# A change to a kernel

A Trainium2 kernel in Tile for eight cores. Each change is traced through the code before it is run; then its result is given, and at the end why.

## The inputs

From the reference program:

~~~python
kernel_name = 'mk_macaron_d1_jaxref_r2_a0cfcf'
_drawn_inputs = setup_float32
def setup_float32(seed: int=0):
    np.random.seed(seed)
    _w = jnp.asarray
    def _L0_attn_setup():
        import jax, jax.numpy as jnp
        import numpy as np
        import math
        B, T, E = (1, 1024, 512)
        H = 16
        D = E // H
        L = 64
        key = jax.random.key(0)
        ks = jax.random.split(key, 7)
        s = lambda fan: 1.0 / math.sqrt(fan)
        return {'hidden_states': jax.random.normal(ks[0], (B, T, E), dtype=jnp.float32), 'Wq': jax.random.normal(ks[1], (E, E), dtype=jnp.float32) * s(E), 'Wk_down': jax.random.normal(ks[2], (L, E), dtype=jnp.float32) * s(E), 'Wv_down': jax.random.normal(ks[3], (L, E), dtype=jnp.float32) * s(E), 'q_to_latent': jax.random.normal(ks[4], (H, D, L), dtype=jnp.float32) * s(D), 'v_up': jax.random.normal(ks[5], (H, L, D), dtype=jnp.float32) * s(L), 'Wout': jax.random.normal(ks[6], (E, E), dtype=jnp.float32) * s(E)}
    _L0_attn_in = _L0_attn_setup()
    def _L0_ffn_setup():
        import jax, jax.numpy as jnp
        import numpy as np
        CAPACITY_RATIO = 0.75
        key = jax.random.key(0)
        k1, k2, k3 = jax.random.split(key, 3)
        B, L, D = (4, 4096, 512)
        x = jax.random.normal(k1, (B, L, D), dtype=jnp.float32)
        w_router = jax.random.normal(k2, (D,), dtype=jnp.float32) * 0.02
        w_block = jax.random.normal(k3, (D, D), dtype=jnp.float32) * 0.02
        return {'x': x, 'w_router': w_router, 'w_block': w_block}
    _L0_ffn_in = _L0_ffn_setup()
    _d = {'L0_attn_hidden_states': _L0_attn_in['hidden_states'], 'L0_attn_Wq': _L0_attn_in['Wq'], 'L0_attn_Wk_down': _L0_attn_in['Wk_down'], 'L0_attn_Wv_down': _L0_attn_in['Wv_down'], 'L0_attn_q_to_latent': _L0_attn_in['q_to_latent'], 'L0_attn_v_up': _L0_attn_in['v_up'], 'L0_attn_Wout': _L0_attn_in['Wout'], 'L0_ffn_w_router': _L0_ffn_in['w_router'], 'L0_ffn_w_block': _L0_ffn_in['w_block']}
    _x0 = _d['L0_attn_hidden_states']
    _d['L0_attn_hidden_states'] = jax.random.normal(jax.random.fold_in(jax.random.key(0), 1), (8, 1024, 512), dtype=_x0.dtype)
    del _x0
    return _d
def setup_float32(seed=0):
    import zlib
    import numpy as np
    out = dict(_drawn_inputs(seed))
    spreads = {}
    factors = {}
    for name, (base, spread) in spreads.items():
        noise = np.random.default_rng([zlib.crc32(name.encode()), seed]).standard_normal(out[name].shape)
        drawn = base * np.exp(spread * noise) if base else spread * noise
        out[name] = jnp.asarray(drawn.astype(out[name].dtype))
    for name, factor in factors.items():
        out[name] = (out[name] * factor).astype(out[name].dtype)
    return out
def setup_inputs():
    return {k: jnp.asarray(v).astype(jnp.bfloat16) for k, v in setup_float32(0).items()}
~~~

## The kernel

This version passes the check below. Parts that the changes do not touch are left out, as marked.

~~~python
from concourse import bass, mybir
from concourse.libnrt import PhysicalAddress, get_dma_mask_from_physical, logical_to_physical_core_id
F = mybir.dt.float32
B = mybir.dt.bfloat16
AF = mybir.ActivationFunctionType
ALU = mybir.AluOpType
AX = mybir.AxisListType
PSUM = bass.MemoryType.PSUM
ET = mybir.EngineType
T, E, H, D, L = 1024, 512, 16, 32, 64
NT, KT_, NCH, CW = 8, 4, 4, 256
KSEL = 768
WARM0, WARM1 = 2.7, 4200
EPS = 1e-5
def input_shard_spec():
    return {"L0_attn_hidden_states": (("core_a", "core_b", "hbm"), None, None)}
# ... lines 17 to 23 stand in the diff
    LAT = {"PE": 0.2, "ACT": 0.17, "DVE": 0.15, "POOL": 0.15, "SP": 2.2}
    SLOTS = {"ms": 2, "cx": 1, "lg3": 1, "lg2": 1, "s": 5}
    SWITCH = 0.108
    HOLD = {"PE": 0.25, "ACT": 0.6, "DVE": 0.8, "POOL": 0.6, "SP": 0.3}
    def __init__(self):
        self.ops, self.ready_keys, self.by_key = [], {}, {}
    def ext(self, key, t):
        self.ready_keys[key] = t
    phase = 0
    last = "lg_62"
    def op(self, eng, cost, fn, r=(), w=(), alloc=None, free=None, prio=0.0, mode=0, cols=0, ph=None):
        ph = self.phase if ph is None else ph
        r = list(r) + (["X"] if ph else []) + (["Y"] if ph == 2 else [])
        o = dict(eng=eng, ph=ph, cost=cost, fn=fn, r=list(r), w=list(w), alloc=alloc, free=list(free or ()), prio=prio, mode=mode, id=len(self.ops), cols=cols)
# ... lines 38 to 41 left out
    def run(self, dummy=None, warm=3900, between=None):
# ... lines 43 to 60 left out
        for o in ops:
            for f in o["free"]:
                freers.setdefault(f, []).append(o["id"])
        tag_of = {o["alloc"][1]: o["alloc"][0] for o in ops if o["alloc"]}
        slots = {t: [0.0] * n for t, n in self.SLOTS.items()}
# ... lines 66 to 70 left out
        for o in ops:
            if nleft[o["id"]] == 0:
                cand[o["eng"]].add(o["id"])
# ... lines 74 to 77 left out
        while done < len(ops):
            best = None
            for e, t in eng_t.items():
                cs = []
                for i in cand[e]:
                    o = ops[i]
                    s = max(t, rt[i])
                    if o["alloc"]:
                        av = slots[o["alloc"][0]]
# ... lines 87 to 116 left out
            if e == "PE":
# ... lines 118 to 120 left out
                hist.append((s, o["cols"]))
# ... lines 122 to 135 left out
            if o["alloc"]:
                slots[o["alloc"][0]].remove(min(slots[o["alloc"][0]]))
            for f in o["free"]:
# ... lines 139 to 156 left out
    def op(self, eng, cost, fn, **kw):
        fn()
def kernel(tc, ins, outs):
    nc = tc.nc
    V, S, G, PE, SP = nc.vector, nc.scalar, nc.gpsimd, nc.tensor, nc.sync
# ... lines 162 to 164 left out
    with tc.tile_pool(name="cst", bufs=1) as cst:
        wk_cm = tc.tile_pool(name="wk", bufs=2, reuse_waits="tile")
        wk = wk_cm.__enter__()
        psM_cm = tc.tile_pool(name="psM", bufs=1, space=PSUM, reuse_waits="tile")
        psM = psM_cm.__enter__()
# ... lines 170 to 175 left out
        S.dma_start(out=wcol[:, :, 0], in_=ins["L0_ffn_w_router"][:].rearrange("(k p) -> p k", p=128))
# ... lines 177 to 183 left out
        wow = cst.tile([128, 4, 2], B, name="wow")
        xw = cst.tile([128, 2, 2], F, name="xw")
# ... lines 186 to 207 left out
        S.activation(out=dum[:], in_=mhalf[:, 0:1], func=AF.Gelu_apprx_tanh)
        wc = cst.tile([128, KT_, E], B, name="wc")
# ... lines 210 to 212 left out
        woT = cst.tile([128, 4, E], B, name="woT")
        x1 = [cst.tile([128, E], F, name=f"x1_{i}") for i in range(NT)]
# ... lines 215 to 228 left out
        yu = [cst.tile([128, 2, E], B, name=f"yu{c}") for c in range(NCH)]
# ... lines 230 to 233 left out
        tiles = {}
        cxb = psM.tile([128, 512], F, name="cxb", tag="cx")
        cxv = cxb[:, 0:264].rearrange("p (a j d) -> p a j d", a=2, j=4)
        sc = Sched()
        mine = dl
        def mm(n, N):
            return n * max(N / 1950.0, 0.026)
        def dps(N):
            return 0.07 + 1.04e-3 * N
# ... lines 243 to 251 left out
        def pt(pool, shape, dt, key, tag, bufs=None):
            kw = {} if bufs is None else {"bufs": bufs}
            tiles[key] = pool.tile(shape, dt, name=key, tag=tag, **kw)
            return tiles[key]
# ... lines 256 to 290 left out
        def f():
            wu = pt(ps, [128, 512], F, "wu", "s")
            for r in range(27):
                PE.matmul(wu[:, 0:128], lhsT=ones[:], rhs=ones[:], start=True, stop=True)
            dm = cxb[:, 264:504]
            PE.matmul(dm, lhsT=zeros[:, 0:128], rhs=zeros[:], start=True, stop=True)
# ... lines 297 to 299 left out
        for i2 in range(4):
            def f(i2=i2):
                tp = pt(ps, [128, 2, KT_, 128], B, f"xtp{i2}", "s")
                for a in range(2):
                    for k in range(KT_):
                        PE.transpose(tp[:, a, k, :], x_sb[i2][:, a, k * 128:(k + 1) * 128], ident[:])
            sc.op("PE", 0.7, f, r=[f"x{i2}"], w=[f"xtp{i2}"], alloc=("s", f"xtp{i2}"), prio=-50 + i2)
            e = "ACT"
            def f(i2=i2, e=e):
                evict(e, xT[i2][:], tiles[f"xtp{i2}"][:])
            sc.op(e, ecost(e, 1024), f, r=[f"xtp{i2}"], w=[f"xT{i2}"], free=[f"xtp{i2}"], prio=-50 + i2)
            for a in range(2):
                i = i2 * 2 + a
                if i < NBN:
                    def f(i=i):
                        st = su.tile([128, 6], F, name=f"st1_{i}", tag="st", bufs=4)
                        V.bn_stats(out=st[:], in_=x_sb[i // 2][:, i % 2, :])
                        V.bn_aggr(out=mv[:, i, :], in_=st[:])
                    sc.op("DVE", 0.68, f, r=[f"x{i2}"], w=["mvA"], prio=-40 + i)
                else:
                    def f(i=i):
                        jk = su.tile([128, E], B, name=f"jk{i}", tag="jk", bufs=2)
                        S.activation(out=jk[:], in_=x_sb[i // 2][:, i % 2, :], func=AF.Square, accum_out=ssq[:, i:i + 1])
                    sc.op("ACT", 0.62, f, r=[f"x{i2}"], w=["ssq"], prio=-45 + i)
            def f(i2=i2):
                if i2 == 0:
                    scp_alloc()
                for a in range(2):
                    for k in range(KT_):
                        PE.matmul(tiles["scp"][:, i2 * 2 + a, :], lhsT=xT[i2][:, a, k, :], rhs=wcol[:, k, :], start=(k == 0), stop=(k == KT_ - 1))
            sc.op("PE", 0.3, f, r=[f"xT{i2}", "wcol"] + (["sc0"] if i2 else []), w=["scp"] + (["sc0"] if i2 == 0 else []), alloc=("cx", "scp") if i2 == 0 else None, prio=-60)
        def f():
            V.tensor_scalar(out=ve1[:, 0:NBN], in0=mv[:, 0:NBN, 1], scalar1=EPS, scalar2=None, op0=ALU.add)
        sc.op("DVE", 0.07, f, r=["mvA"], w=["ve1a"], prio=-30)
        def f():
            G.tensor_tensor(out=rstd1[:, 0:NBN], in0=ve1[:, 0:NBN], in1=mhalf[:, 0:NBN], op=ALU.pow)
        sc.op("POOL", 1.3, f, r=["ve1a"], w=["rstd1"], prio=-30)
        def f():
            swp = pt(psM, [128, 1], F, "swp", "ms", 2)
            for k in range(KT_):
                PE.matmul(swp[:], lhsT=wcol[:, k, 0:1].to_broadcast([128, 128]), rhs=ones[:, 0:1], start=(k == 0), stop=(k == KT_ - 1))
        sc.op("PE", 0.11, f, r=["wcol"], w=["swp"], alloc=("ms", "swp"), prio=-30)
        sc.op("DVE", 0.07, lambda: V.tensor_copy(out=sumw[:], in_=tiles["swp"][:]), r=["swp"], w=["sumw"], free=["swp"], prio=-30)
        def f():
            V.tensor_scalar(out=tmp1[:], in0=mv[:, :, 0], scalar1=sumw[:, 0:1], scalar2=None, op0=ALU.mult)
            V.tensor_tensor(out=tmp1[:], in0=tiles["scp"][:, :, 0], in1=tmp1[:], op=ALU.subtract)
        sc.op("DVE", 0.28, f, r=["mvA", "sumw", "scp"], w=["tmp1"], free=["scp"], prio=-30)
        sc.op("DVE", 0.1, lambda: V.tensor_tensor(out=s1[:], in0=tmp1[:], in1=rstd1[:], op=ALU.mult), r=["tmp1", "rstd1"], w=["s1"], prio=-30)
        for kk in range(4):
            def f(kk=kk):
                cm = pt(ps, [128, E], F, "cm", "s") if kk == 0 else tiles["cm"]
                PE.matmul(cm[:], lhsT=onem[:], rhs=wb[:, kk, :], start=(kk == 0), stop=(kk == KT_ - 1))
# ... lines 352 to 357 left out
        def wtrans(key, dst, srcs, dep, prio, parts=128):
            def f():
                tq = pt(ps, [parts, E], B, "tw" + key, "s")
                for a in range(4):
                    PE.transpose(tq[:, a * 128:(a + 1) * 128], srcs[a], ident[:])
# ... lines 363 to 366 left out
        wok = ["woT"]
        for h in range(4):
            def f(h=h):
                rp = pt(ps, [128, CW], F, f"rpa{h}", "s")
                for i in range(2):
                    ii = h * 2 + i
                    PE.matmul(rp[:, i * 128:(i + 1) * 128], lhsT=s1[:, ii:ii + 1].to_broadcast([128, 128]), rhs=identf[:], start=True, stop=True)
# ... lines 374 to 376 left out
        for i in range(NT):
            p = -15 if i < 2 else -8
            for kk in range(2):
                def f(i=i, kk=kk):
                    hp = pt(ps, [128, E], F, f"h1_{i}", "s") if kk == 0 else tiles[f"h1_{i}"]
                    for k in (2 * kk, 2 * kk + 1):
                        PE.matmul(hp[:], lhsT=xT[i // 2][:, i % 2, k, :], rhs=wc[:, k, :], start=(k == 0), stop=(k == KT_ - 1))
                sc.op("PE", 0.53, f, r=[f"xT{i // 2}", "wc"] + ([f"h1a{i}"] if kk else []), w=[f"h1{'ab'[kk]}{i}"], alloc=("s", f"h1_{i}") if kk == 0 else None, prio=p + 0.1 * i, cols=1024)
            def f(i=i):
                g = wt([128, E], B, f"g1_{i}", "g1", 8, su)
                S.activation(out=g[:], in_=tiles[f"h1_{i}"][:], func=AF.Gelu_apprx_tanh, scale=rstd1[:, i:i + 1])
            sc.op("ACT", 0.58, f, r=[f"h1b{i}", "rstd1"], w=[f"g1_{i}", "gelus"], free=[f"h1_{i}"], prio=p + 0.1 * i)
        def rank_ops(pref, s_col, srow_, c, pf, pool, prio, need, gcopies):
# ... lines 390 to 412 left out
            def f():
                cnt = pt(psM, [128, 2], F, f"cnt{pref}{c}", "ms", 2)
# ... lines 415 to 419 left out
            sc.op("PE", 0.48, f, r=[f"eq{pref}{c}"] + [f"G{pref}{c}_{j}" for j in range(4)], w=[f"cnt{pref}{c}"], alloc=("ms", f"cnt{pref}{c}"), prio=prio)
        def ffn1_out(c, prio):
# ... lines 422 to 426 left out
            def f():
                V.tensor_scalar(out=a1[:], in0=tiles[f"cnta{c}"][:], scalar1=KSEL - 0.5, scalar2=0.5, op0=ALU.is_lt, op1=ALU.mult)
                V.scalar_tensor_tensor(out=c1[:], in0=a1[:], scalar=0.5, in1=rstd1[:, sl], op0=ALU.subtract, op1=ALU.mult)
                V.tensor_tensor(out=c0[:], in0=c1[:], in1=mv[:, sl, 0], op=ALU.mult)
                V.tensor_scalar(out=c1[:], in0=c1[:], scalar1=-1.0, scalar2=1.0, op0=ALU.mult, op1=ALU.add)
            sc.op("DVE", 0.72, f, r=[f"cnta{c}", "rstd1"], w=[f"a1{c}"], free=[f"cnta{c}"], prio=prio)
            for a in range(2):
                i = 2 * c + a
                e = "DVE" if c == 0 else "POOL"
                def f(a=a, i=i, e=e):
                    y = wt([128, E], F, f"y1_{i}", "y1", 2, su)
                    (V if e == "DVE" else G).tensor_scalar(out=y[:], in0=x_sb[c][:, a, :], scalar1=c1[:, a:a + 1], scalar2=c0[:, a:a + 1], op0=ALU.mult, op1=ALU.add)
                sc.op(e, 0.4 if e == "DVE" else 0.75, f, r=[f"a1{c}"], w=[f"y{i}"], prio=prio)
                def f(a=a, i=i):
                    V.scalar_tensor_tensor(out=x1[i][:], in0=tiles[f"g1_{i}"][:], scalar=a1[:, a:a + 1], in1=tiles[f"y1_{i}"][:], op0=ALU.mult, op1=ALU.add)
                sc.op("DVE", 0.66, f, r=[f"y{i}", f"g1_{i}"], w=[f"x1_{i}"], prio=prio)
        def stat_ops(key, c, ap, dep, prio):
            for j in range(2):
                def f(j=j):
                    st = wt([128, 2, 6], F, f"bs{key}{c}", "bs", 4)
                    V.bn_stats(out=st[:, j, :], in_=ap(j))
                sc.op("DVE", 0.61, f, r=dep(j), w=[f"bs{key}{c}{j}"], prio=prio)
            def f():
                mv_ = wt([128, 2, 2], F, f"mv{key}{c}", "mv", 4)
                st = tiles[f"bs{key}{c}"]
                for j in range(2):
                    V.bn_aggr(out=mv_[:, j, :], in_=st[:, j, :])
                ve = wt([128, 2], F, f"ve{key}{c}", "ve", 4)
                V.tensor_scalar(out=ve[:], in0=mv_[:, :, 1], scalar1=EPS, scalar2=None, op0=ALU.add)
            sc.op("DVE", 0.36, f, r=[f"bs{key}{c}0", f"bs{key}{c}1"], w=[f"st{key}{c}0", f"st{key}{c}1"], prio=prio)
            def f():
                rs = wt([128, 2], F, f"rs{key}{c}", "rs", 4)
                G.tensor_tensor(out=rs[:], in0=tiles[f"ve{key}{c}"][:], in1=mhalf[:, 0:2], op=ALU.pow)
            sc.op("POOL", 0.67, f, r=[f"st{key}{c}0", f"st{key}{c}1"], w=[f"rs{key}{c}"], prio=prio)
        def tr_ops(key, src, dep, prio, eng="DVE"):
            if eng == "SP":
                for a in range(2):
                    def f(a=a):
                        xt = wt([128, KT_, 2, 128], B, f"xt{key}", "xtb" if key[0] == "b" else "xt", 4 if key[0] == "b" else 3)
                        SP.dma_start_transpose(out=xt[:, :, a, :], in_=src()[:, a, :])
                    sc.op("SP", 1.17, f, r=dep(a), w=[f"xt{key}", f"xt{key}{a}"], prio=prio)
                return
            for a in range(2):
                def f(a=a):
                    tp = pt(psM, [128, KT_, 128], B, f"tp{key}{a}", "ms", 2)
                    for k in range(KT_):
                        PE.transpose(tp[:, k, :], src()[:, a, k * 128:(k + 1) * 128], ident[:])
                sc.op("PE", 0.27, f, r=dep(a), w=[f"tp{key}{a}"], alloc=("ms", f"tp{key}{a}"), prio=prio, cols=512)
                def f(a=a):
                    xt = wt([128, KT_, 2, 128], B, f"xt{key}", "xtb" if key[0] == "b" else "xt", 4 if key[0] == "b" else 3)
                    evict(eng, xt[:, :, a, :], tiles[f"tp{key}{a}"][:])
                sc.op(eng, ecost(eng, 512), f, r=[f"tp{key}{a}"], w=[f"xt{key}", f"xt{key}{a}"], free=[f"tp{key}{a}"], prio=prio)
        def qkv(c, prio, eng="DVE", teng="SP"):
            stat_ops("l", c, lambda j: x1[2 * c + j][:], lambda j: [f"x1_{2 * c + j}"], prio)
            for j in range(2):
                def f(j=j):
                    xa = wt([128, 2, E], B, f"xa{c}", "xa", 2)
                    V.tensor_scalar(out=xa[:, j, :], in0=x1[2 * c + j][:], scalar1=tiles[f"mvl{c}"][:, j, 0:1], scalar2=tiles[f"rsl{c}"][:, j:j + 1], op0=ALU.subtract, op1=ALU.mult)
# ... lines 485 to 487 left out
            def f():
                lp = pt(psM, [128, CW], F, f"lp{c}", "ms", 2)
                for k in range(KT_):
                    PE.matmul(lp[:], lhsT=wlT[:, k, :], rhs=xt(k), start=(k == 0), stop=(k == KT_ - 1))
            sc.op("PE", mm(4, 256), f, r=[f"xta{c}", "wlT"], w=[f"lp{c}"], alloc=("ms", f"lp{c}"), prio=prio, cols=1024)
            def f():
                lat = wt([128, CW], B, f"lat{c}", "lat", 2)
                evict("DVE", lat[:], tiles[f"lp{c}"][:])
            sc.op("DVE", dps(256), f, r=[f"lp{c}"], w=[f"lat{c}"], free=[f"lp{c}"], prio=prio)
            for hq in range(2):
                for a in range(2):
                    def f(hq=hq, a=a):
                        qp = pt(psM, [128, 2, CW], F, f"qp{c}{hq}", "ms", 2) if a == 0 else tiles[f"qp{c}{hq}"]
                        q = hq * 2 + a
                        for k in range(KT_):
                            PE.matmul(qp[:, a, :], lhsT=wqT[:, k, q * 128:(q + 1) * 128], rhs=xt(k), start=(k == 0), stop=(k == KT_ - 1))
                    sc.op("PE", mm(4, 256), f, r=[f"xta{c}"] + wqk + ([f"qp{c}{hq}0"] if a else []), w=[f"qp{c}{hq}{a}"], alloc=("ms", f"qp{c}{hq}") if a == 0 else None, prio=prio + hq, cols=1024)
                sc.op("DVE", dps(512), lambda hq=hq: evict("DVE", Qc[c][:, 2 * hq:2 * hq + 2, :], tiles[f"qp{c}{hq}"][:]), r=[f"qp{c}{hq}1"], w=[f"Q{c}_{hq}"], free=[f"qp{c}{hq}"], prio=prio + hq)
                def f(hq=hq):
                    kp = pt(psM, [128, 2, CW], F, f"kp{c}{hq}", "ms", 2)
                    for a in range(2):
                        q = hq * 2 + a
                        PE.matmul(kp[:, a, :], lhsT=q2lT[:, q * 128:(q + 1) * 128], rhs=tiles[f"lat{c}"][0:64, :], start=True, stop=True)
                sc.op("PE", mm(2, 256), f, r=[f"lat{c}", "q2lT"], w=[f"kp{c}{hq}"], alloc=("ms", f"kp{c}{hq}"), prio=prio + hq, cols=256)
                sc.op(eng, ecost(eng, 512), lambda hq=hq: evict(eng, Kc[c][:, 2 * hq:2 * hq + 2, :], tiles[f"kp{c}{hq}"][:]), r=[f"kp{c}{hq}"], w=[f"K{c}_{hq}"], free=[f"kp{c}{hq}"], prio=prio + hq)
            for j in range(2):
                def f(j=j):
                    vp = pt(psM, [128, E], F, f"vp{c}{j}", "ms", 2)
                    PE.matmul(vp[:], lhsT=tiles[f"lat{c}"][64:128, j * 128:(j + 1) * 128], rhs=vup[64:128, :, :].rearrange("p h d -> p (h d)"), start=True, stop=True)
                sc.op("PE", mm(1, 512), f, r=[f"lat{c}", "vup"], w=[f"vp{c}{j}"], alloc=("ms", f"vp{c}{j}"), prio=prio + 1, cols=256)
                sc.op(eng, ecost(eng, 512), lambda j=j: evict(eng, Vt[2 * c + j][:, :, 0:32], tiles[f"vp{c}{j}"][:].rearrange("p (h d) -> p h d", d=32)), r=[f"vp{c}{j}"], w=[f"V{2 * c + j}"], free=[f"vp{c}{j}"], prio=prio + 1)
        def ffn2(c, pf):
            sc.phase = (0, 1, 1, 2)[c]
# ... lines 521 to 534 stand in the diff
            def f():
                wp = pt(psM, [128, 4, 2], F, "wowp", "ms", 2)
                for q in range(4):
                    for k in range(KT_):
                        PE.matmul(wp[:, q, :], lhsT=wo_n[:, k, q * 128:(q + 1) * 128], rhs=wcol[:, k, :], start=(k == 0), stop=(k == KT_ - 1))
            sc.op("PE", 0.45, f, r=["wo_n", "wcol"], w=["wowp"], alloc=("ms", "wowp"), prio=300)
            def f():
                V.tensor_copy(out=wow[:], in_=tiles["wowp"][:])
                V.tensor_scalar(out=nsw[:], in0=sumw[:], scalar1=-1.0 / E, scalar2=None, op0=ALU.mult)
            sc.op("DVE", 0.14, f, r=["wowp", "sumw"], w=["wow", "wo_done"], free=["wowp"], prio=300)
            for j in range(2):
                sc.op("DVE", 0.72, lambda j=j: V.scalar_tensor_tensor(out=dl[3][:, j, :], in0=x1[6 + j][:], scalar=1.0, in1=wbc[:], op0=ALU.mult, op1=ALU.mult, accum_out=xw[:, j, 0:1]), r=[f"x1_{6 + j}"], w=["xw"], prio=560)
            sc.op("DVE", 0.07, lambda: V.tensor_scalar(out=xw[:, :, 1], in0=tiles["mvl3"][:, :, 0], scalar1=float(E), scalar2=None, op0=ALU.mult), r=["stl30", "stl31"], w=["xw"], prio=400)
# ... lines 548 to 554 stand in the diff
                tr_ops(f"c{c}", lambda: tiles[f"cn{c}"], lambda a: [f"cn{c}_{q}" for q in range(4)], prio, "SP")
                cT = lambda: tiles[f"xtc{c}"]
                ck = f"xtc{c}"
            else:
                cT = lambda: wt([128, 4, 2, 128], B, f"cT{c}", "cT", 1)
                ck = f"cT{c}"
                for q in range(4):
                    def f(q=q):
                        tp = ptt([128, 2, 128], B, f"ctp{c}{q}", "ms" if q < 3 else "lg2")
                        for a in range(2):
# ... lines 565 to 589 stand in the diff
                stat_ops("f", c, lambda j: x2()[:, j, :], lambda j: [f"x2_{c}{j}"], prio + 1 * st)
            else:
                A, rawc, mu2, ssq3 = (cst.tile(sh, F, name=n) for sh, n in (([128, 2, 2], "A3"), ([128, 2], "rawc"), ([128, 2], "mu2"), ([128, 2], "ssq3")))
                mvf, vef, rsf = (cst.tile(sh, F, name=n) for sh, n in (([128, 2, 2], "mvf3"), ([128, 2], "vef3"), ([128, 2], "rsf3")))
                tiles["mvf3"], tiles["rsf3"] = mvf, rsf
# ... lines 595 to 604 stand in the diff
                    V.tensor_scalar(out=vef[:], in0=vef[:], scalar1=0.0, scalar2=EPS, op0=ALU.max, op1=ALU.add)
                sc.op("DVE", 0.25, f, r=["ssq3", "mu2"], w=["vef3"], prio=prio + st)
                sc.op("POOL", 0.67, lambda: G.tensor_tensor(out=rsf[:], in0=vef[:], in1=mhalf[:, 0:2], op=ALU.pow), r=["vef3"], w=["rsf3"], prio=prio + st)
                sc.op("DVE", 0.13, lambda: V.scalar_tensor_tensor(out=s2[:, 6:8], in0=rawc[:], scalar=0.5, in1=rsf[:], op0=ALU.mult, op1=ALU.mult), r=["rawc", "rsf3"], w=["s2_3"], prio=prio + st)
                sc.phase = 2
            def f():
                rh = wt([128, 2], F, f"rh{c}", "rh", 2)
                V.tensor_scalar(out=rh[:], in0=tiles[f"rsf{c}"][:], scalar1=0.5, scalar2=None, op0=ALU.mult)
            sc.op("DVE", 0.07, f, r=[f"rsf{c}"], w=[f"rh{c}"], prio=prio + 1.5 * st)
            for j in range(2):
                def f(j=j):
                    xn = wt([128, 2, E], B, f"xn{c}", "xn", 4)
                    V.tensor_scalar(out=xn[:, j, :], in0=x2()[:, j, :], scalar1=tiles[f"mvf{c}"][:, j, 0:1], scalar2=tiles[f"rh{c}"][:, j:j + 1], op0=ALU.subtract, op1=ALU.mult)
                sc.op("DVE", 0.5, f, r=[f"rh{c}"] + ([f"xn{c}0"] if j else []), w=[f"xn{c}{j}"], prio=prio + 2 * st if c < 3 else 695)
            tr_ops(f"b{c}", lambda: tiles[f"xn{c}"], lambda a: [f"xn{c}{a}"], prio + 2 * st if c < 3 else 695, "SP" if c < NCH - 1 else "ACT")
            if c < NCH - 1:
                def f():
                    sp_ = pt(psM, [128, 2, 2], F, f"sp{c}", "ms", 2)
                    for j in range(2):
                        for k in range(KT_):
                            PE.matmul(sp_[:, j, :], lhsT=tiles[f"xtb{c}"][:, k, j, :], rhs=wcol[:, k, :], start=(k == 0), stop=(k == KT_ - 1))
                sc.op("PE", 0.22, f, r=[f"xtb{c}"], w=[f"sp{c}"], alloc=("ms", f"sp{c}"), prio=prio + 2 * st)
                sc.op("DVE", 0.07, lambda: V.tensor_copy(out=s2[:, 2 * c:2 * c + 2], in_=tiles[f"sp{c}"][:, :, 0]), r=[f"sp{c}"], w=[f"s2_{c}"], free=[f"sp{c}"], prio=prio + 2 * st)
            for j in range(2):
                sc.op("POOL" if c < 3 else "DVE", 1.11 if c < 3 else 0.66, lambda j=j: (G if c < 3 else V).tensor_tensor(out=yu[c][:, j, :], in0=x2()[:, j, :], in1=tiles[f"xn{c}"][:, j, :], op=ALU.add), r=[f"xn{c}{j}"], w=[f"yu{c}{j}"], prio=prio + 2 * st if c < 3 else pf + 2)
            ffn2(c, pf)
        sc.op("ACT", 1.4, lambda: S.activation(out=dum[:], in_=mhalf[:, 0:1], func=AF.Exp), r=["gelus"], w=["exptab"], prio=-40)
        psL_box = []
        def psL():
            if not psL_box:
                psS_cm.__exit__(None, None, None)
                psL_cm = tc.tile_pool(name="psL", bufs=1, space=PSUM, reuse_waits="tile")
                psL_box.append((psL_cm, psL_cm.__enter__()))
            return psL_box[0][1]
        slot = 0
        first_slot = {}
        chunks = []
        for c in range(NCH):
# ... lines 643 to 658 left out
        first_slot[NCH] = slot
        left = {}
        started = set()
        def group(c, g, cap, k):
# ... lines 663 to 670 left out
            def f():
                lg = pt(psL(), [128, cap, 512], F, f"lg_{k}", f"lg{cap}")
                for b in range(2):
                    for u, (q, sp, j) in enumerate(g):
                        N = 128 if (dg[u] and b) else CW
# ... lines 676 to 680 left out
            sc.op("PE", 0.27, f, r=sorted(need) + ["exptab"], w=[f"lg_{k}"], alloc=(f"lg{cap}", f"lg_{k}"), prio=k * 10 - (60 if k < 4 else 0), mode=1, cols=n * 128)
            pks = [None] * n
            for ri, (u0, u1, d) in enumerate(runs):
                w = 384 if d else 512
                def f(u0=u0, u1=u1, w=w):
                    p = wt([128, cap, 512], B, f"p_{k}", f"p{cap}", 3)
                    S.activation(out=p[:, u0:u1, :w], in_=tiles[f"lg_{k}"][:, u0:u1, :w], func=AF.Exp, scale=0.125)
                back = [f"av_{k - 6}"] if k >= 6 else []
                sc.op("ACT", 0.051 + 0.833e-3 * (u1 - u0) * w, f, r=[f"lg_{k}"] + back, w=[f"p0_{k}_{ri}"], free=[f"lg_{k}"], prio=k * 10 + ri * 0.1)
                pk = f"p0_{k}_{ri}"
                if d:
                    def f(u0=u0, u1=u1):
                        v = tiles[f"p_{k}"][:, u0:u1, :].rearrange("p n (b w) -> p n b w", w=256)[:, :, :, 0:128]
                        G.affine_select(out=v, in_=v, pattern=[[0, u1 - u0], [0, 2], [1, 128]], compare_op=ALU.is_ge, fill=0.0, base=0, channel_multiplier=-1)
# ... lines 695 to 699 left out
            for qi, q in enumerate(qs):
                us = [(u, sp, j) for u, (q_, sp, j) in enumerate(g) if q_ == q]
                first = (c, q) not in started
                started.add((c, q))
# ... lines 704 to 720 left out
                sc.op("PE", 0.027 * nb, f, r=sorted({pks[u] for u, _, _ in us}) + vs + ([f"cxs{c}{q}"] if not first else []), w=([f"av_{k}"] if qi == len(qs) - 1 else []) + [f"cxd{c}{q}"] + ([f"cxs{c}{q}"] if first else []),
                      alloc=("cx", f"cx{c}_{q}") if first else None, prio=k * 10 + 21, cols=33 * nb)
                if last:
                    def f(q=q):
                        cn = wt([128, 2, E], B, f"cn{c}", "cn", 3)
                        cx = cxv
                        V.reciprocal(out=recs[:, c, q, :, :], in_=cx[:, :, :, 32])
                        V.tensor_tensor(out=cn[:, :, q * 128:(q + 1) * 128].rearrange("p a (j d) -> p a j d", d=32), in0=cx[:, :, :, 0:32],
                                        in1=recs[:, c, q, :, :].unsqueeze(3).to_broadcast([128, 2, 4, 32]), op=ALU.mult)
                    sc.op("DVE", 0.5, f, r=[f"cxd{c}{q}"], w=[f"cn{c}_{q}"], free=[f"cx{c}_{q}"], prio=k * 10 + 20)
        eqb = {}
        def topk2(m, prio):
            def f():
                rp = ptt([128, CW], F, f"rpb{m}", "ms" if m < 3 else "lg3")
                for a in range(2):
                    i = 2 * m + a
                    PE.matmul(rp[:, a * 128:(a + 1) * 128], lhsT=s2[:, i:i + 1].to_broadcast([128, 128]), rhs=identf[:], start=True, stop=True)
            sc.op("PE", 0.53, f, r=[f"s2_{m}"], w=[f"rpb{m}"], alloc=("ms" if m < 3 else "lg3", f"rpb{m}"), prio=prio)
            sc.op("DVE", dps(256), lambda: evict("DVE", srow2[:, m * CW:(m + 1) * CW], tiles[f"rpb{m}"][:]), r=[f"rpb{m}"], w=[f"srow2_{m}"], free=[f"rpb{m}"], prio=prio)
# ... lines 740 to 746 left out
            def f():
                eq = wt([128, 2, 128], B, f"eqb{m}", f"eqb{m}", 1, cst)
                for a in range(2):
                    i = 2 * m + a
                    V.scalar_tensor_tensor(out=eq[:, a, :], in0=srow2[:, i * 128:(i + 1) * 128], scalar=s2[:, i:i + 1], in1=tri[:], op0=ALU.is_equal, op1=ALU.mult)
# ... lines 752 to 756 left out
        def part(c, prio):
            def f():
                cnt = pt(psM, [128, 2], F, f"cntp{c}", "ms", 2)
# ... lines 760 to 764 left out
            sc.op("PE", 0.38, f, r=[f"Gb{c}", f"eqb{c}"], w=[f"cntp{c}"], alloc=("ms", f"cntp{c}"), prio=prio)
            sc.op("DVE", 0.1, lambda: V.tensor_scalar(out=thr[c][:], in0=tiles[f"cntp{c}"][:], scalar1=-1.0, scalar2=KSEL - 0.5, op0=ALU.mult, op1=ALU.add), r=[f"cntp{c}"], w=[f"thr{c}"], free=[f"cntp{c}"], prio=prio)
        def mix(c, prio):
            sc.phase = 1 if c < 2 else 2
            def f():
                cnt = ptt([128, 2], F, f"cntb{c}", "lg2")
# ... lines 771 to 778 left out
            sc.op("PE", 0.48 if c == 3 else 0.12, f, r=[f"Gx{c}", f"thr{c}"] if c < 3 else [f"Gb{c}", f"eqb{c}"], w=[f"cntb{c}"], alloc=("lg2", f"cntb{c}"), prio=prio)
            sel = cst.tile([128, 2], F, name=f"sel{c}")
            tiles[f"sel{c}"] = sel
            def f():
                if c < 3:
                    V.tensor_tensor(out=sel[:], in0=tiles[f"cntb{c}"][:], in1=thr[c][:], op=ALU.is_lt)
                else:
                    V.tensor_scalar(out=sel[:], in0=tiles[f"cntb{c}"][:], scalar1=KSEL - 0.5, scalar2=None, op0=ALU.is_lt)
            sc.op("DVE", 0.1, f, r=[f"cntb{c}"], w=[f"sel{c}"], free=[f"cntb{c}"], prio=prio)
            sc.phase = 1 if c == 0 else 2
            def f():
                for a in range(2):
                    V.tensor_scalar(out=mine[c][:, a, :], in0=dl[c][:, a, :], scalar1=tiles[f"sel{c}"][:, a:a + 1], scalar2=None, op0=ALU.mult)
                V.tensor_tensor(out=mine[c][:], in0=mine[c][:], in1=yu[c][:], op=ALU.add)
            sc.op("DVE", 1.1, f, r=[f"sel{c}", f"dl{c}", f"yu{c}0", f"yu{c}1"] + (["sel1", "dl1"] if c == 0 else []), w=[f"mine{c}"] + (["Y"] if c == 0 else []), prio=prio)
        ffn1_out(0, -30)
        box = {}
        def close_su():
# ... lines 797 to 799 left out
            box["tl"] = tl_cm
            box["every"] = [tl_.tile([128, 7, 2, E], B, name=f"ev{c}") for c in range(3)]
        sc.op("SP", 0.01, close_su, r=[f"x1_{i}" for i in range(NT)] + ["wo_done"], w=["su_closed"], prio=5000)
        qkv(0, -28, "ACT", "ACT")
        ffn1_out(1, -20)
        qkv(1, -5, "ACT", "ACT")
        for c in (2, 3):
            ffn1_out(c, first_slot[c] * 10 - 10 * QD - 1)
            qkv(c, first_slot[c] * 10 - 10 * QD)
        for gk in chunks:
            group(*gk)
        for c in range(NCH):
            post(c, POSTP[c] * 10, POSTS, POSTF[c])
        sc.phase = 0
# ... lines 814 to 823 stand in the diff
        def enter_cc():
            box["ev3"] = nc.dram_tensor("ev3", [7, 128, 2, E], B)
            box["whole"] = [e[:] for e in box["every"]] + [box["ev3"][:]]
            box["cm"] = tc.collective(replica_groups=[list(range(8))], shared_outs=box["whole"], sems=2 * NCH)
            box["cc"] = box["cm"].__enter__()
        npl = len(chunks) - 1
        sc.op("ACT", 1.4, lambda: S.activation(out=dum[:], in_=mhalf[:, 0:1], func=AF.Gelu_apprx_tanh), r=[f"p0_{npl}_0"], w=["gelutab"], prio=641, ph=0)
        sc.op("POOL", 1.2, enter_cc, r=["xtb20", "xtb21", "su_closed", f"av_{npl}"], w=["cc"], prio=641)
        def keep_warm():
            PE.matmul(cxb[:, 264:504], lhsT=zeros[:, 0:128], rhs=zeros[:], start=False, stop=True, skip_group_check=True)
        fl = cst.tile([128, 4], F, name="fl")
        okb = cst.tile([128, 1], B, name="okb")
        flg = cst.tile([1, 1], mybir.dt.int32, name="flg")
        rv = recs[:].rearrange("p c q a j -> p (c q a j)")
        def reduce_recs(o, lo, hi):
            V.tensor_reduce(out=fl[:, o:o + 1], in_=rv[:, lo:hi], axis=AX.X, op=ALU.min)
            V.tensor_reduce(out=fl[:, o + 2:o + 3], in_=rv[:, lo:hi], axis=AX.X, op=ALU.add)
        cns = [f"cn{c}_{q}" for c in range(NCH) for q in range(4)]
        sc.op("DVE", 0.4, lambda: reduce_recs(0, 0, 120), r=cns[:-1], w=["fl0"], prio=645)
        def f():
            reduce_recs(1, 120, 128)
            V.tensor_scalar(out=fl[:, 0:2], in0=fl[:, 0:2], scalar1=1e-20, scalar2=None, op0=ALU.is_ge)
            V.scalar_tensor_tensor(out=fl[:, 0:2], in0=fl[:, 2:4], scalar=1e20, in1=fl[:, 0:2], op0=ALU.is_le, op1=ALU.mult)
            V.tensor_tensor(out=okb[:], in0=fl[:, 0:1], in1=fl[:, 1:2], op=ALU.mult)
        sc.op("DVE", 0.4, f, r=cns + ["fl0", "cT3"], w=["okb"], prio=635)
        def f():
            tiles["okp"] = cxb[0:1, 504:505]
            PE.matmul(cxb[0:1, 504:505], lhsT=okb[:], rhs=ones[:, 0:1], start=True, stop=True, skip_group_check=True)
        sc.op("PE", 0.1, f, r=["okb", "op300"], w=["okp"], alloc=("cx", "okp"), prio=630)
        sc.op("ACT", 0.2, lambda: S.copy(out=flg[:], in_=tiles["okp"]), r=["okp"], w=["flg"], free=["okp"], prio=640)
        sc.op("DVE", 0.1, lambda: None, r=["flg", "sw", "x2_30", "x2_31", "cc", "xw"] + [f"yu{c}{j}" for c in range(3) for j in range(2)] + [f"thr{c}" for c in range(3)] + [f"xtb{c}" for c in range(3)], w=["X"], prio=600)
        def between(body):
            box["ms"].__exit__(None, None, None)
# ... lines 857 to 863 left out
            box["ms"] = tc.manual_schedule(engines={ET.PE, ET.Activation, ET.DVE, ET.Pool, ET.SP})
            box["ms"].__enter__()
        def slow():
# ... lines 867 to 876 left out
            for c in range(NCH):
                for q in range(4):
                    for j in range(4):
                        js = slice(32 * j, 32 * j + 32)
                        for tt in range(2):
                            N = c * CW + (tt + 1) * 128
                            col = (q * 4 + j) * 2 + tt
                            lg = psL().tile([128, 2, 512], F, name="slg", tag="lg2")
# ... lines 885 to 888 left out
                            V.tensor_tensor(out=lf[:, N - 128:N], in0=lf[:, N - 128:N], in1=maskb, op=ALU.add)
                            V.tensor_reduce(out=mcol[:, col:col + 1], in_=lf[:, 0:N], axis=AX.X, op=ALU.max)
                for q in range(4):
                    first = True
                    for j in range(4):
                        js = slice(32 * j, 32 * j + 32)
                        mp = psM.tile([128, CW], F, name="smp", tag="ms", bufs=2)
# ... lines 896 to 899 left out
                        for sp in range(c + 1):
                            d = sp == c
                            lg = psL().tile([128, 2, 512], F, name="slt", tag="lg2")
                            lu = lg[:, 0, :].rearrange("p (b w) -> p b w", b=2)
                            for b in range(2):
# ... lines 905 to 907 left out
                                S.activation(out=pS[:, b, o:], in_=lu[:, b, o:], func=AF.Exp, scale=0.125)
# ... lines 909 to 919 left out
                x2 = [tiles["x2_3"][:, j, :] for j in range(2)] if c == NCH - 1 else x2S
                for a in range(2):
                    tp = psM.tile([128, 4, 128], B, name="stp", tag="ms", bufs=2)
# ... lines 923 to 925 left out
                for j in range(2):
                    op = psM.tile([128, E], F, name="sop", tag="ms", bufs=2)
                    for q in range(4):
                        PE.matmul(op[:], lhsT=cTS[:, q, j, :], rhs=woT[:, q, :], start=(q == 0), stop=(q == 3))
                    V.tensor_tensor(out=x2[j], in0=op[:], in1=x1[2 * c + j][:], op=ALU.add)
                if c == NCH - 1:
                    sw_mm(cTS)
                    continue
                xn, xtb = tiles[f"xn{c}"], tiles[f"xtb{c}"]
                for j in range(2):
                    st = cst_s["st"]
                    V.bn_stats(out=st[:, 0:6], in_=x2[j])
                    V.bn_aggr(out=st[:, 6:8], in_=st[:, 0:6])
                    V.tensor_scalar(out=st[:, 8:9], in0=st[:, 7:8], scalar1=EPS, scalar2=None, op0=ALU.add)
# ... lines 940 to 961 left out
        cst_s = {"st": cst.tile([128, 12], F, name="sst")}
        box["ms"] = ms_cm
        sc.run(dummy=(0.124, 240, WARM0, keep_warm), warm=WARM1, between=between)
# ... lines 965 to 968 left out
        part = lambda c, hf: (every[c][:, 0:3, :, :], every[c][:, 3:7, :, :])[hf] if c < 3 else (box["ev3"][0:3, :, :, :], box["ev3"][3:7, :, :, :])[hf]
# ... lines 970 to 972 left out
        for arm in tc.SwitchCoreId([mybir.EngineType.Pool, mybir.EngineType.SP], n=128):
# ... lines 974 to 982 left out
            else:
                cc.wait_entry_barrier(synchronizes=whole)
                ns = [sum(bin(get_dma_mask_from_physical(logical_to_physical_core_id(root + r, arm.node_id_4), dst)).count("1") for r in rs) for rs in (range(1, 4), range(4, 8))]
                for c in range(NCH):
                    SP.dma_start(out=out[0, c * 256:(c + 1) * 256, :].rearrange("(a p) d -> p a d", p=128), in_=mine[c][:])
                    for hf, rs in enumerate((range(1, 4), range(4, 8))):
                        cc.wait_inc(cc.sems[2 * c + hf], ns[hf], acquire=[part(c, hf)])
# ... lines 990 to 995 left out
~~~

## The check

Each version is built for the chip and then run in the instruction-level simulator with its race detector on. The run must end, and the outputs must be finite and agree with the reference within bounds. A version can fail by a data race, a semaphore race, a deadlock, NaN or inf, wrong values, a read of memory that it has not written, or a refusal by the build. The simulator fills memory that was never written with NaN and refuses most reads of bytes that still belong to an earlier tile. Tile gives a tile its slot at its first write; tiles of one tag take their slots in the order in which the code first writes them, while other ready work may be reordered; a deadlock over slots is found when the kernel is built.

## Change 1, to the kernel above

~~~diff
--- before.py
+++ after.py
@@ -17,7 +17,9 @@
 QD = 5
 GPOOL = set()
 GAP = 0.3
-POSTP = (100, 102, 104, 64)
+POSTP = (100, 102, 52, 64)
+TKP = (1500, 1500, 570)
+PTP = 590
 POSTS = 5
 POSTF = (642, 645, 646, 700)
 class Sched:
@@ -521,14 +523,20 @@
             for j in range(2):
                 for kk in range(2):
                     def f(j=j, kk=kk):
-                        hp = pt(psM, [128, E], F, f"h2_{c}{j}", "ms", 2) if kk == 0 else tiles[f"h2_{c}{j}"]
+                        if kk == 0 and c == 2:
+                            pt(psM, [128, E], F, f"h2_{c}{j}", "ms", 2)
+                        elif kk == 0 and j == 0:
+                            t = psL().tile([128, 3, 512], F, name=f"h2_{c}", tag="lg3")
+                            tiles[f"h2_{c}0"], tiles[f"h2_{c}1"] = t[:, 0, :], t[:, 1, :]
+                        hp = tiles[f"h2_{c}{j}"]
                         for k in (2 * kk, 2 * kk + 1):
-                            PE.matmul(hp[:], lhsT=tiles[f"xtb{c}"][:, k, j, :], rhs=wc[:, k, :], start=(k == 0), stop=(k == KT_ - 1))
-                    sc.op("PE", mm(2, 512), f, r=[f"xtb{c}{j}"] + ([f"thr2", "ctp32"] if c == 0 else []) + ([f"h2_{c}{j}0"] if kk else []), w=[f"h2_{c}{j}{kk}"], alloc=("ms", f"h2_{c}{j}") if kk == 0 else None, prio=pf, cols=1024)
+                            PE.matmul(hp if c != 2 else hp[:], lhsT=tiles[f"xtb{c}"][:, k, j, :], rhs=wc[:, k, :], start=(k == 0), stop=(k == KT_ - 1))
+                    al = None if kk else ("ms", f"h2_{c}{j}") if c == 2 else ("lg3", f"h2_{c}") if j == 0 else None
+                    sc.op("PE", mm(2, 512), f, r=[f"xtb{c}{j}"] + ([f"h2_{c}{j}0"] if kk else [f"h2_{c}00"] if j and c != 2 else []), w=[f"h2_{c}{j}{kk}"], alloc=al, prio=pf, cols=1024)
                 def f(j=j):
                     g = wt([128, 2, E], B, f"gl{c}", "gl", 4)
-                    S.activation(out=g[:, j, :], in_=tiles[f"h2_{c}{j}"][:], func=AF.Gelu_apprx_tanh, scale=2.0)
-                sc.op("ACT", 0.58, f, r=[f"h2_{c}{j}1", "gelutab"], w=[f"gl{c}{j}"], free=[f"h2_{c}{j}"], prio=pf)
+                    S.activation(out=g[:, j, :], in_=tiles[f"h2_{c}{j}"] if c != 2 else tiles[f"h2_{c}{j}"][:], func=AF.Gelu_apprx_tanh, scale=2.0)
+                sc.op("ACT", 0.58, f, r=[f"h2_{c}{j}1", "gelutab"], w=[f"gl{c}{j}"], free=[f"h2_{c}{j}" if c == 2 else f"h2_{c}"], prio=pf)
                 sc.op("DVE", 0.66, lambda j=j: V.scalar_tensor_tensor(out=dl[c][:, j, :], in0=tiles[f"gl{c}"][:, j, :], scalar=0.5, in1=tiles[f"xn{c}"][:, j, :], op0=ALU.mult, op1=ALU.subtract), r=[f"gl{c}{j}"], w=[f"dl{c}"], prio=pf + 1 if c != 2 else 683, ph=2 if c == 2 else None)
             sc.phase = 0
         def score_cols():
@@ -548,7 +556,7 @@
         def sw_mm(cT_):
             for j in range(2):
                 for q in range(4):
-                    PE.matmul(tiles["op3"][:, 2, 2 * j:2 * j + 2], lhsT=cT_[:, q, j, :], rhs=wow[:, q, :], start=(q == 0), stop=(q == 3))
+                    PE.matmul(tiles["sw"][:, 2 * j:2 * j + 2], lhsT=cT_[:, q, j, :], rhs=wow[:, q, :], start=(q == 0), stop=(q == 3))
         def post(c, prio, st, pf):
             x2 = lambda: wt([128, 2, E], F, f"x2_{c}", "x2", 2)
             if c < NCH - 1:
@@ -565,25 +573,19 @@
                             PE.transpose(tp[:, a, :], tiles[f"cn{c}"][:, a, q * 128:(q + 1) * 128], ident[:])
                     sc.op("PE", mm(2, 128), f, r=[f"cn{c}_{q}"], w=[f"ctp{c}{q}"], alloc=("ms" if q < 3 else "lg2", f"ctp{c}{q}"), prio=prio, cols=256)
                     sc.op("DVE", dps(256), lambda q=q: evict("DVE", cT()[:, q, :, :], tiles[f"ctp{c}{q}"][:]), r=[f"ctp{c}{q}"], w=[f"cT{c}"], free=[f"ctp{c}{q}"], prio=prio)
-            def opw(j):
-                if c < NCH - 1:
-                    return tiles[f"op{c}{j}"][:]
-                return tiles["op3"][:, j, :]
             for j in range(2):
                 for qq in range(2):
                     def f(j=j, qq=qq):
-                        if c < NCH - 1:
-                            if qq == 0:
-                                pt(psM, [128, E], F, f"op{c}{j}", "ms", 2)
-                        elif j == 0 and qq == 0:
-                            tiles["op3"] = psL().tile([128, 3, 512], F, name="op3", tag="lg3")
+                        op = pt(psM, [128, E], F, f"op{c}{j}", "ms", 2) if qq == 0 else tiles[f"op{c}{j}"]
                         for q in (2 * qq, 2 * qq + 1):
-                            PE.matmul(opw(j), lhsT=cT()[:, q, j, :], rhs=woT[:, q, :], start=(q == 0), stop=(q == 3))
-                    al = (("ms", f"op{c}{j}") if c < NCH - 1 else ("lg3", "op3") if j == 0 else None) if qq == 0 else None
-                    sc.op("PE", mm(2, 512), f, r=[ck] + wok + ([f"op{c}{j}0"] if qq else ["op300"] if c == 3 and j else []), w=[f"op{c}{j}{qq}"], alloc=al, prio=prio + 1 * st, cols=1024)
-                sc.op("DVE", dps(512), lambda j=j: V.tensor_tensor(out=x2()[:, j, :], in0=opw(j), in1=x1[2 * c + j][:], op=ALU.add), r=[f"op{c}{j}1", f"x1_{2 * c + j}"] + ([f"yu{c - 2}0", f"yu{c - 2}1"] if c >= 2 else []), w=[f"x2_{c}{j}"], free=[f"op{c}{j}" if c < 3 else "op3"], prio=prio + 1 * st)
+                            PE.matmul(op[:], lhsT=cT()[:, q, j, :], rhs=woT[:, q, :], start=(q == 0), stop=(q == 3))
+                    sc.op("PE", mm(2, 512), f, r=[ck] + wok + ([f"op{c}{j}0"] if qq else ["op300"] if c == 3 and j else []), w=[f"op{c}{j}{qq}"], alloc=("ms", f"op{c}{j}") if qq == 0 else None, prio=prio + 1 * st, cols=1024)
+                sc.op("DVE", dps(512), lambda j=j: V.tensor_tensor(out=x2()[:, j, :], in0=tiles[f"op{c}{j}"][:], in1=x1[2 * c + j][:], op=ALU.add), r=[f"op{c}{j}1", f"x1_{2 * c + j}"] + ([f"yu{c - 2}0", f"yu{c - 2}1"] if c >= 2 else []), w=[f"x2_{c}{j}"], free=[f"op{c}{j}"], prio=prio + 1 * st)
             if c == NCH - 1:
-                sc.op("PE", 0.25, lambda: sw_mm(cT()), r=[ck, "wow", "op300"], w=["sw"], prio=prio + st)
+                def f():
+                    tiles["sw"] = cxb[:, 506:510]
+                    sw_mm(cT())
+                sc.op("PE", 0.25, f, r=[ck, "wow", "op300", "cn3_3"], w=["sw"], prio=prio + st)
             if c == NCH - 1:
                 sc.phase = 1
             if c < NCH - 1:
@@ -595,10 +597,10 @@
                 for j in range(2):
                     sc.op("ACT", 0.52, lambda j=j: S.activation(out=dl[3][:, j, :], in_=x2()[:, j, :], func=AF.Square, accum_out=ssq3[:, j:j + 1]), r=[f"x2_{c}{j}", "xw", "gelutab"], w=["ssq3"], prio=prio + st)
                 def f():
-                    V.tensor_tensor(out=A[:], in0=tiles["op3"][:, 2, 0:4].rearrange("p (j k) -> p j k", j=2), in1=xw[:], op=ALU.add)
+                    V.tensor_tensor(out=A[:], in0=tiles["sw"].rearrange("p (j k) -> p j k", j=2), in1=xw[:], op=ALU.add)
                     V.tensor_scalar(out=mvf[:, :, 0], in0=A[:, :, 1], scalar1=1.0 / E, scalar2=None, op0=ALU.mult)
                     V.tensor_tensor(out=mu2[:], in0=mvf[:, :, 0], in1=mvf[:, :, 0], op=ALU.mult)
-                sc.op("DVE", 0.4, f, r=["sw", "xw"], w=["mu2"], free=["op3"], prio=prio + st)
+                sc.op("DVE", 0.4, f, r=["sw", "xw"], w=["mu2"], prio=prio + st)
                 sc.op("DVE", 0.13, lambda: V.scalar_tensor_tensor(out=rawc[:], in0=A[:, :, 1], scalar=nsw[:, 0:1], in1=A[:, :, 0], op0=ALU.mult, op1=ALU.add), r=["mu2", "wow"], w=["rawc"], prio=prio + st)
                 def f():
                     V.scalar_tensor_tensor(out=vef[:], in0=ssq3[:], scalar=1.0 / E, in1=mu2[:], op0=ALU.mult, op1=ALU.subtract)
@@ -814,10 +816,10 @@
         score_cols()
         for c in range(NCH):
             sc.phase = 2 * int(c == NCH - 1)
-            topk2(c, 1500 if c < NCH - 1 else 710)
+            topk2(c, TKP[c] if c < NCH - 1 else 710)
         sc.phase = 0
         for c in range(NCH - 1):
-            part(c, 1510)
+            part(c, PTP)
         for c in range(NCH):
             mix(c, (640, 644, 684, 720)[c])
         sc.phase = 0
~~~

### Trace

1. Hunks in order.
   - Constants: `POSTP[2]` goes from 104 to 52, and `TKP` and `PTP` are new priorities.
   - `ffn2`: the h2 tiles of c = 0, 1, 3 move from two `ms` banks to one `lg3` tile `[128,3,512]` F (3 banks). c = 2 stays on `ms`, and the reads `thr2`, `ctp32` go.
   - `sw_mm`: output moves from `op3[:, 2, ...]` to `tiles["sw"]`.
   - `post`: chunk 3's output projection moves from `op3` (`lg3`) to `op30`, `op31` on `ms`. `tiles["sw"] = cxb[:, 506:510]`, with `cn3_3` added to the reads.
   - The `A` op reads `tiles["sw"]` and loses `free=["op3"]`.
   - `topk2` and `part` take the new priorities.

2. Names in `ffn2`. For c = 0, j = 0, kk = 0, the `elif` makes `t` and sets `h2_00 = t[:,0,:]`, `h2_01 = t[:,1,:]`. At j = 1, kk = 0 neither branch runs and `hp` is the slice; the read `[f"h2_{c}00"] if j and c != 2` puts this op after the one that made it. At kk = 1 the read `h2_{c}{j}0` orders it. For c = 2, `pt` stores `h2_20` and `h2_21`, and `hp[:]` is used. The slices are APs and are passed without `[:]`. Each slice is 512 × 4 = 2048 bytes, one bank, so each matmul stays in one bank and j = 0 and j = 1 do not clear each other's bits.

3. Slot accounting. `alloc` for c = 0 is `("lg3","h2_0")`, and both gelus carry `free=["h2_0"]`. `freers` appends ids per key, so two freers of one key are a form the scheduler was built with: the old `op3` had three. For c = 2 the keys match per j. The name is consistent in `alloc` and `free`.

4. Can `h2_0` take `lg3` too early and lock up? Its gelu reads `gelutab`, which reads `p0_{npl}_0`, the exp of the last group. If `h2_0` held the only `lg3` slot while a cap-3 group remained, that group could never get its tile. The apparent unit count is 16 × (1+2+3+4) = 160; with caps 3 and 2 alternating that is about 64 groups. This matches `last = "lg_62"` and a `POSTP` of 64. Group priorities then end near 630, below `pf` = 642. When the slot frees, a waiting cap-3 group competes at the same time with the lower number. The selection lines 87 to 116 are left out, so whether a not-yet-ready group can lose the slot is not shown. The old guard `thr2`, `ctp32` protected `ms`, which `h2_0` no longer uses. This stays a residual risk of D; no printed line forces it.

5. Other `lg3` users after the groups: `h2_0` (phase 0), `h2_1` (phase 1), `h2_3` and `rpb3` (phase 2). Each freer waits only on its own matmuls and, for the gelus, on `gelutab`, already emitted by then. `rpb3` needs `s2_3`, which needs no `lg3` tile now that `op3` is gone. `slow()` uses only `lg2` and `ms` in the printed lines, so an `lg3` tile alive across the conditional does not block it there.

6. `ms` now carries `op30` and `op31`. Each is opened at qq = 0, closed at qq = 1, read by the DVE add, and freed by it; all of this is phase 0. X reads `x2_30` and `x2_31`, so both are out of `ms` before `slow()` takes `smp`, `stp`, `sop`. Two slots, and neither of the two waits for the other's release: no cycle between them. The removed third column bank had only `sw` in it.

7. The new place of `sw`. `cxb` is 512 fp32, one bank. Columns 0:264 hold the contexts, 264:504 the warm-up target, 504 `okp`, 506:510 `sw`: disjoint and within 512. `sw_mm` uses `start=(q == 0)`, and the Trainium skill's PSUM page says such a matmul clears the written-bits of the whole bank over the quadrants it writes. Would that break an open context sum? The op now reads `cn3_3`, whose writer consumes the closing context of chunk 3. The `cx` slot count is 1, and `fl0` reads all `cns` but the last, which places `cn3_3` last. No context group is open then.

8. Does anything cut a `sw` group in two? j = 0 runs q = 0..3 to its stop before j = 1 starts, inside one scheduled op, and the dummy is put in by the scheduler between ops. A later clear takes bits, not data: `okp` with `start=True` writes column 504 only, and `keep_warm` with `start=False` adds or overwrites zeros in 264:504. So `sw` keeps its value until the `A` op in phase 1. The j = 1 start clears the j = 0 bits, but that group is complete.

9. Bank conflict: DVE reads `sw`, ACT reads `okp`, PE writes `keep_warm`, all in one bank. All are accesses of the one tile `cxb`, and Tile serializes any same-bank pair of two engines within a tensor. The same mechanism has to cover DVE's context reads against the warm matmuls. No bare race is found.

10. Group check: `keep_warm` and `okp` pass `skip_group_check=True`, while `sw_mm` does not. `keep_warm` has no start, so its flag has a reason. `sw` is a proper start-to-stop chain. Whether some left-out context matmul leaves a group formally open in that bank is not visible, lines 704 to 720 being omitted. H stays possible, without support in a printed line.

11. `slow()`: `sw_mm(cTS)` writes `tiles["sw"]`, set earlier by a phase 0 op that X reads as `"sw"`. The `A` op is phase 1, so it reads after either path. `x2` for the last chunk still uses `tiles["x2_3"]`, and no printed line reads `op3` any more.

12. Reordering by `POSTP[2]` = 52, priority 520: can `x2_2` overtake `x2_1` in a two-slot tag? `x2_2` waits on `yu00`, `yu01`, and chunk 1's contexts finish near group 19, against about 38 for chunk 2. Overtaking would need chunk 1's post to starve from about group 19 to about 38, although PE has idle time while ACT runs exp. `x2_3` still waits on `yu10`, `yu11`. `part` at 590 reads `Gb` and `eqb`, so its inputs remain ordered by keys.

13. Weighing: names, banks and slots agree through the change. The riskiest new access is `sw` in the shared context bank; the added `"cn3_3"` closes it on data, and the serialization of `cxb` closes it on collisions. The residue is early capture of `lg3` (D) and the unseen group state (H). The forecast is that the version will pass.

Verdict before the run: it passes the check (chance of passing: 72 in 100).

### Result

The version passed the check.

## Why change 1 passed

A near version deadlocked:

~~~text
concourse.bass_interp.DeadlockException: Deadlock detected!
Tile cntb0_2474 (needed by I-2475, InstMatmult from kernel.py::776) is waiting for a slot of tag 'lg2' of pool 'psL' (bufs=1); all of that tag's slots are held by sw_2411.
If the tiles on a line above must be live at the same time, raise bufs= for their tag or give some of them another tag.
Core 0, ins I-2476, InstMatmult from kernel.py::776 deadlocked waiting for instruction I-2475, InstMatmult from kernel.py::776 to start in instruction I-2476
Core 0, ins I-2477, InstMatmult from kernel.py::776 deadlocked waiting for instruction I-2476, InstMatmult from kernel.py::776 to start in instruction I-2477
[cut]
~~~

From that version to this one:

~~~diff
--- before.py
+++ after.py
@@ -584,7 +584,7 @@
             if c == NCH - 1:
                 def f():
-                    tiles["sw"] = psL().tile([128, 2, 512], F, name="sw", tag="lg2")[:, 0, 0:4]
+                    tiles["sw"] = cxb[:, 506:510]
                     sw_mm(cT())
-                sc.op("PE", 0.25, f, r=[ck, "wow", "op300"], w=["sw"], alloc=("lg2", "sw"), prio=prio + st)
+                sc.op("PE", 0.25, f, r=[ck, "wow", "op300", "cn3_3"], w=["sw"], prio=prio + st)
             if c == NCH - 1:
                 sc.phase = 1
@@ -601,5 +601,5 @@
                     V.tensor_scalar(out=mvf[:, :, 0], in0=A[:, :, 1], scalar1=1.0 / E, scalar2=None, op0=ALU.mult)
                     V.tensor_tensor(out=mu2[:], in0=mvf[:, :, 0], in1=mvf[:, :, 0], op=ALU.mult)
-                sc.op("DVE", 0.4, f, r=["sw", "xw"], w=["mu2"], free=["sw"], prio=prio + st)
+                sc.op("DVE", 0.4, f, r=["sw", "xw"], w=["mu2"], prio=prio + st)
                 sc.op("DVE", 0.13, lambda: V.scalar_tensor_tensor(out=rawc[:], in0=A[:, :, 1], scalar=nsw[:, 0:1], in1=A[:, :, 0], op0=ALU.mult, op1=ALU.add), r=["mu2", "wow"], w=["rawc"], prio=prio + st)
                 def f():
~~~

The easiest place to break was a tile opened in phase 0 and read last in phase 1. `sw` is such a value: `sw_mm(cT())` runs in phase 0, and the op that reads it into `A` comes after `sc.phase = 1`.

The near version gave `sw` its own tile of tag `lg2`, which the message says has `bufs=1`. That tile could not be released before the `A` op. The mix matmul for chunk 0, also phase 1, takes `ptt([128, 2], F, f"cntb{c}", "lg2")`. The message names that pair: `cntb0_2474` waits for the slot held by `sw_2411`. The accesses of `sw` after X are the `A` read, and the write of `sw` by `sw_mm(cTS)` in `slow()`.

The rule that a slot is held until its tile's accessors finish comes from the Tile model, and the message shows the slot still held by `sw`. This version takes no slot: `tiles["sw"] = cxb[:, 506:510]` lies in a tile that lives throughout, so `lg2` is left to the cap-2 groups, `ctp33`, `cntb` and the `slg` and `slt` tiles of `slow()`.

The columns are free: contexts end at 264, warm-up uses 264:504, and `okp` uses 504. Starting a group there clears written-bits across the bank (PSUM page), so no context sum may be open. The reads `ck` and `"cn3_3"` put `sw` after chunk 3's contexts. No chip run settles this.

The trace in hindsight. Steps 7 and 8 decided it, with the columns and the group's start in `cxb`. The trace missed what the move avoids: a live `lg2` slot across X.

Step 5 is false: "Each freer waits only on its own matmuls and, for the gelus, on `gelutab`". `op` adds "X" for phase 1 and "X" plus "Y" for phase 2, so the freers of `h2_1`, `h2_3` and `rpb3` wait on those too.

Step 7 is false: "which places `cn3_3` last". The read list of `fl0` does not order `cn3_3`.

Steps 4 and 10 left the scheduler and an open group to unseen lines; the pass settles both for the build and the simulator. Step 4's 64 groups was an estimate.

To carry over. When a PSUM value written before a phase boundary is read after it, check which single-slot tag it holds meanwhile and who else takes that tag; if it moves into a shared bank, check that no sum there is open when its group starts.
